# A change to a kernel

A Trainium2 kernel in raw Bass. Each change is traced through the code before it is run; then its result is given, and at the end why.

## The inputs

From the reference program:

~~~python
kernel_name = 'mk_adj_preln_d1_adj_256_38f256'
_drawn_inputs = setup_inputs
def setup_inputs(seed: int = 0):
    np.random.seed(seed)
    _w = jnp.asarray
    def _rec_inputs():
        import jax
        import jax.numpy as jnp
        _gk = jax.random.key(seed)
        x = -0.0005207 + 1.001 * jax.random.normal(jax.random.fold_in(_gk, 1), (8192, 256), jnp.float32)
        _w = (1.0 + jnp.arange(8192, dtype=jnp.float32)) ** -0.5
        _w = _w / _w.mean()
        _pij = jnp.clip(0.000488281 * _w[:, None] * _w[None, :], 0.0, 1.0)
        _a = jax.random.uniform(jax.random.fold_in(_gk, 2), (8192, 8192)) < _pij
        _a = jnp.logical_or(_a, jnp.eye(8192, dtype=bool))
        _af = _a.astype(jnp.float32)
        adj = _af
        return x, adj
    x, adj = _rec_inputs()
    def _L0_gnn_setup():
        import jax, jax.numpy as jnp
        import numpy as np
        N = 8192
        F = 256
        NEG_INF = -9000000000000000.0
        ALPHA = 0.2
        THRESH = 1e-06
        key = jax.random.key(seed)
        k1, k2, k3, k4 = jax.random.split(key, 4)
        x = jax.random.normal(k1, (N, F), jnp.float32)
        h0 = jax.random.normal(k2, (N, F), jnp.float32)
        limit = float(np.sqrt(6.0 / (2 * F + 1)) * 1.414)
        a = jax.random.uniform(k3, (2 * F, 1), jnp.float32, -limit, limit)
        temp = jnp.zeros((5,), jnp.float32)
        adj = jax.random.bernoulli(k4, 0.005, (N, N)).astype(jnp.float32)
        adj = jnp.maximum(adj, jnp.eye(N, dtype=jnp.float32))
        return {'x': x, 'h0': h0, 'a': a, 'temp': temp, 'adj': adj, 'l': 1}
    _L0_gnn_all = _L0_gnn_setup()
    _L0_gnn_in = {k: v for k, v in _L0_gnn_all.items() if k in ('h0', 'a', 'temp', )}
    del _L0_gnn_all
    return {
        "x": x,
        "adj": adj,
        "L0_gnn_h0": _L0_gnn_in["h0"],
        "L0_gnn_a": _L0_gnn_in["a"],
        "L0_gnn_temp": _L0_gnn_in["temp"],
    }
def setup_inputs(seed=0):
    import zlib
    import numpy as np
    out = dict(_drawn_inputs(seed))
    spreads = {'L0_gnn_temp': (0.0, 0.8)}
    factors = {}
    for name, (base, spread) in spreads.items():
        noise = np.random.default_rng([zlib.crc32(name.encode()), seed]).standard_normal(out[name].shape)
        drawn = base * np.exp(spread * noise) if base else spread * noise
        out[name] = jnp.asarray(drawn.astype(out[name].dtype))
    for name, factor in factors.items():
        out[name] = (out[name] * factor).astype(out[name].dtype)
    return out
~~~

## The kernel

This version passes the check below. Parts that the changes do not touch are left out, as marked.

~~~python
import concourse.bass as bass
from concourse import mybir
from contextlib import ExitStack
fp32 = mybir.dt.float32
i32 = mybir.dt.int32
bf16 = mybir.dt.bfloat16
ALU = mybir.AluOpType
ACT = mybir.ActivationFunctionType
AX = mybir.AxisListType
def adj_preln_kernel(nc, x, adj, h0, a, temp, out):
    N, F = x.shape
    P = 128
    NT = N // P
# ... lines 14 to 16 left out
    HALF = N // 2
    NG = NT // GT
    NS = NT - 1
    CW = 1024
    CB = CW // P
    CP = N // CW // 2
# ... lines 23 to 25 left out
    HEAD = 8
    KG = 4
    KC0 = KR + 2
    RING = 4
    FW = 512
    NB = N // FW
    EMPTY = float(-2 ** (NB + 8))
    J0 = float(127 * FW - 1)
    OUT = float(2 * N)
# ... lines 35 to 41 left out
    with ctx:
# ... lines 43 to 48 left out
        haug_d = nc.dram_tensor("haug_d", (N, AUG), fp32).ap()
        feat_d = nc.dram_tensor("feat_d", (N, F), fp32).ap()
        f2_d = nc.dram_tensor("f2_d", (NT, P), fp32).ap()
        dense_d = nc.dram_tensor("dense_d", (N, F), fp32).ap()
        pt_d = nc.dram_tensor("pt_d", (NT, P, N), fp32).ap()
        sc_d = nc.dram_tensor("sc_d", (P, N), fp32).ap()
# ... lines 55 to 63 left out
        INVZ = sb("INVZ", [P, NT])
# ... lines 65 to 81 left out
        ZQ = sb("ZQ", [P, NT, 2])
        CTL = sb("CTL", [1, NT, 2], i32)
        ARR = sb("ARR", [1, NT], i32)
        kcc = sb("kcc", [1, 2])
        FLG = sb("FLG", [1, NT])
        LIST = sb("LIST", [1, NT], i32)
        COUNT = sb("COUNT", [1, 1], i32)
        R = sb("R", [P, 6 * CW + 2 * CB * AUG + AUG])
        W2 = sb("W2", [P, 2, N])
        X = R[:, 0:2 * GT * F].rearrange("p (u b f) -> p u b f", u=2, b=GT)
        HO = 2 * GT * F
        H = R[:, HO:HO + 2 * GT * AUG].rearrange("p (u b f) -> p u b f", u=2, b=GT)
# ... lines 94 to 101 left out
        F2B = W2[:, 1, :]
# ... lines 103 to 106 left out
        RINGS = [(R[:] if v < 2 else W2F)[:, (v % 2) * KF:(v % 2 + 1) * KF].rearrange("p (k f) -> p k f", k=KS1) for v in range(RING)]
        XR, H0R, FR, OR = (W2F[:, 2 * KF + i * RING * F:2 * KF + (i + 1) * RING * F].rearrange("p (v f) -> p v f", v=RING) for i in range(4))
        RWR = W2F[:, 2 * KF + 4 * RING * F:2 * KF + 4 * RING * F + RING * P].rearrange("p (v e) -> p v e", v=RING)
        TR = W2F[:, 2 * KF + 4 * RING * F + RING * P:2 * KF + 4 * RING * F + RING * P + 2 * F].rearrange("p (u f) -> p u f", u=2)
        SG = sb("SG", [P, 2, N], bf16)
# ... lines 112 to 157 left out
        IDT = sb("IDT", [P, RING], i32)
        IDR = sb("IDR", [P, RING, KR], i32)
        WSR = sb("WSR", [P, RING, KR])
# ... lines 161 to 183 left out
        ksm = sb("ksm", [1, 8])
        back = sb("back", [1, NT])
        ONE_R = sb("ONE_R", [1, NT])
        lkey = sb("lkey", [1, 3, NT])
# ... lines 188 to 208 left out
        class Steps:
            def __init__(self, eng, s, base, per):
                self.eng, self.s, self.base, self.per, self.k = eng, s, base, per, 0
            def mark(self, ins):
                self.k += 1
                ins.then_inc(self.s, 1)
            def need(self):
                self.eng.wait_ge(self.s, self.base + self.k)
            def __call__(self, ins):
                self.mark(ins)
                self.need()
            def end(self):
                assert self.k == self.per, self.k
# ... lines 222 to 238 left out
        f2_stored = sem("f2_stored")
# ... lines 240 to 244 left out
        f2b_loaded = sem("f2b_loaded")
        sg_ready = [[sem(f"sg_ready{u}{h}") for h in range(2)] for u in range(2)]
# ... lines 247 to 253 left out
        def at_least(eng, s, v):
            if not (isinstance(v, int) and v <= 0):
# ... lines 256 to 258 left out
        def signs(act, t, q, u, h):
            act.wait_ge(adj_loaded[u][h], 16 * q + 16)
            nc.scalar.activation(SG[:, u, half(h)], W2[:, u, half(h)], ACT.Sign, scale=2.0 ** 100,
                                 bias=ABOVE[:], accum_out=DEG[:, u, h:h + 1]).then_inc(sg_ready[u][h], 1)
            if h == 0:
                nc.scalar.mul(SDG[:, u], ident[:], DROP[:, bass.ds(t + 1, 1)]).then_inc(self_ready, 1)
        def fold(pe, t, q, u, b0, b1):
# ... lines 266 to 268 left out
            for b in range(b0, b1):
                if b % (NB // 2) == 0:
                    pe.wait_ge(sg_ready[u][b // (NB // 2)], q + 1)
# ... lines 272 to 278 left out
        def prepare_sync(sp):
            sp.dma_start(SELF[:], adj.rearrange("a b -> (a b)")[0:N * N:N + 1].rearrange("(t p) -> p t", p=P), allow_slow_non_contiguous=True).then_inc(diag_loaded, 16)
            sp.dma_start(a_row[:], a.rearrange("f one -> one f").broadcast_to([P, 2 * F])).then_inc(consts_loaded, 16)
            sp.dma_start(temp_b[:], temp.rearrange("(one k) -> one k", one=1).broadcast_to([P, 5])).then_inc(consts_loaded, 16)
# ... lines 283 to 293 left out
        def prepare_gpsimd(pool):
# ... lines 295 to 301 left out
            nc.gpsimd.memset(ONE_R[:], 1.0)
# ... lines 303 to 310 left out
            nc.gpsimd.memset(FLG[:, 0:1], 0.0)
            nc.gpsimd.memset(CTL[:, 0], 1)
# ... lines 313 to 321 left out
            nc.gpsimd.iota(OFFS[:].rearrange("one (g s) -> one g s", s=FW // P), pattern=[[0, NT * P // FW], [-P, FW // P]], base=FW - P, channel_multiplier=0).then_inc(tri_set, 1)
# ... lines 323 to 325 left out
            nc.gpsimd.memset(SLOTW[:, KC - 1:KC], float(2 - KC))
            nc.gpsimd.affine_select(out=TRI[:], in_=TRI[:], compare_op=ALU.is_gt, fill=0.0, base=0,
                                    pattern=[[1, P]], channel_multiplier=-1)
            nc.gpsimd.iota(back[:], pattern=[[-1, NT]], base=NT, channel_multiplier=0, allow_small_or_imprecise_dtypes=True)
# ... lines 330 to 371 left out
        def prepare_vector(dve):
            step = Steps(dve, prep_step, 0, 4 + 10 * NG)
# ... lines 374 to 386 left out
            def norm(g):
                u = g % 2
                dve.wait_ge(sqrt_made, g + 1)
                step(nc.vector.reciprocal(sm[:, u, 2], sm[:, u, 1]))
                step(nc.vector.tensor_tensor(sm[:, u, 3], sm[:, u, 2], sm[:, u, 0], ALU.mult))
                step(nc.vector.tensor_tensor(sm[:, u, 2], sm[:, u, 3], sm[:, u, 1], ALU.add))
                step(nc.vector.reciprocal(sm[:, u, 3], sm[:, u, 2]))
# ... lines 394 to 396 left out
            def dots(g, b0, b1):
# ... lines 398 to 400 left out
                else:
                    step.need()
                for b in range(b0, b1):
                    for k, (col, w) in enumerate(((COL_F1, a_row[:, 0:F]), (COL_F2, a_row[:, F:2 * F]))):
                        ins = nc.vector.scalar_tensor_tensor(jnk[:, 2 * (b - b0) + k], H[:, u, b, 0:F], 1.0, w, ALU.mult, ALU.mult,
                                                             accum_out=H[:, u, b, col:col + 1])
# ... lines 407 to 415 left out
            for b in range(NB):
                nc.vector.tensor_scalar_mul(FOLD[:, b], ident[:], float(2 ** (b + 8)))
# ... lines 418 to 423 left out
            step(nc.vector.reciprocal(coe[:], one_m[:]))
# ... lines 425 to 427 left out
            for g in range(NG):
# ... lines 429 to 434 left out
                if g == 0:
                    own = Steps(dve, self_step, 0, 2)
                    dve.wait_ge(diag_loaded, 16)
                    own(nc.vector.tensor_scalar(SELF[:], SELF[:], 0.0, None, ALU.is_gt))
                    own(nc.vector.tensor_scalar(SELF2[:], SELF[:], 2 * NEG, -NEG, ALU.mult, ALU.add))
                    nc.vector.tensor_tensor(DROP[:], DROP[:], SELF[:], ALU.mult).then_inc(drop_set, 1)
                    own.end()
            step.end()
            dve.wait_ge(h_done[1], NG // 2)
            step = Steps(dve, self_step, 2, 4)
# ... lines 445 to 448 left out
            step(nc.vector.tensor_scalar(SELF2[:], SELF[:], 2.0, float(-N), ALU.mult, ALU.add))
            step.end()
# ... lines 451 to 471 left out
        NCH = N // FW
# ... lines 473 to 496 left out
        s1_step = sem("s1_step")
        s2_step = sem("s2_step")
        s3_step = sem("s3_step")
        def turns(eng, body, head, stop, last, between=None):
            for t in range(head):
                body(t, t // 2, t % 2, lambda l: 0 <= t - l < NS)
# ... lines 503 to 507 left out
            for t in range(stop, last):
                body(t, t // 2, t % 2, lambda l: 0 <= t - l < NS)
        def earlier(t, q, u, l):
            return t - l, q - (l + 1 - u) // 2, (u + l) % 2
        def slots_of(eng, t):
            return eng.value_load(CTL[0:1, bass.ds(t, 1), 0:1].rearrange("a b c -> a (b c)"), min_val=1, max_val=KS1)
        def arrival_of(eng, t):
            return eng.value_load(CTL[0:1, bass.ds(t, 1), 1:2].rearrange("a b c -> a (b c)"), min_val=16, max_val=16 * KS1 * NT)
        def gather_slots(pool, t, g, ids, table, w, arrived, **limit):
            slots = slots_of(pool, t)
            def one(k):
# ... lines 519 to 522 left out
            def some(k):
                for i in range(k, k + KG):
                    one(i)
# ... lines 526 to 541 left out
                        if i == k:
                            do(i)
                        else:
                            with eng.If(slots > i + 1):
                                do(i)
                    if k + KG < KR:
                        some(k + KG)
            some(KG)
        def diagonals(act, t, u, weights, begun, done):
            slots = slots_of(act, t)
            def one(k):
                nc.scalar.mul(DG[:, u, k], ident[:], weights[:, k:k + 1])
            first_slots(act, slots, one)
            act.drain().then_inc(begun, 1)
            other_slots(act, slots, one)
            act.drain().then_inc(done, 1)
        def first_products(pe, slots, u, g):
            nc.tensor.matmul(ACCS[u], ZB[:], COLS[:, 0:F], start=True, stop=False)
            first_slots(pe, slots, lambda k: nc.tensor.matmul(ACCS[u], DG[:, u, k], g[:, k, 0:F], start=False, stop=False))
        def other_products(pe, slots, u, g, rw, done):
            other_slots(pe, slots, lambda k: nc.tensor.matmul(ACCS[u], DG[:, u, k], g[:, k, 0:F], start=False, stop=False))
            nc.tensor.matmul(ACCS[u], rw, g[:, KR, 0:F], start=False, stop=True).then_inc(done, 1)
        with nc.Block() as block:
            @block.sync
# ... lines 566 to 576 stand in the diff
                            sp.wait_ge(prod_ready, 3)
                        else:
                            at_least(sp, feat_made, ts - 1)
                        sp.dma_start(HTS[:, us], haug_d[bass.ds(ts * P + P, P), :]).then_inc(own_h_loaded[us], 16)
                    if 0 <= t < NT if isinstance(t, int) else True:
                        at_least(sp, turned0, t - 1)
                        sp.dma_start(SCB[:, u], sc_d[:, bass.ds(t * P, P)]).then_inc(scb_loaded[u], 16)
                    if 0 <= t - 3 < NT if isinstance(t, int) else True:
                        sp.wait_ge(ptb_ready, t - 2)
                        sp.dma_start(pt_d[0, :, bass.ds(t * P - 3 * P, P)], PTB[:, 1 - u]).then_inc(ptb_kept[1 - u], 16)
                    if live(4):
                        ts, qs, us = earlier(t, q, u, 4)
                        sp.wait_ge(feat_made, ts + 1)
                        sp.dma_start(feat_d[bass.ds(ts * P + P, P), :], FTS[:, us]).then_inc(feat_kept[us], 16)
                    if live(-4):
                        for h in range(2):
                            sp.wait_ge(sg_ready[u][h], q + 2)
                            sp.dma_start(W2[:, u, half(h)], adj[bass.ds(t * P + 5 * P, P), half(h)]).then_inc(adj_loaded[u][h], 16)
                sp.wait_ge(f2_copied, 1)
                sp.dma_start(f2_d, f2t[:]).then_inc(f2_stored, 16)
                for w in range(2):
                    sp.sem_inc(ptb_kept[w], 16)
                sp.wait_ge(f2_stored, 16)
                f2_row = f2_d.rearrange("t p -> (t p)").rearrange("(one n) -> one n", one=1)
# ... lines 601 to 612 left out
                for h in range(2):
                    sp.wait_ge(sg_ready[0][h], 1)
# ... lines 615 to 618 left out
                for h in range(2):
                    sp.wait_ge(sg_ready[1][h], 1)
# ... lines 621 to 624 left out
                turns(sp, body, 4, NS - 5, NS + 4)
                sp.wait_ge(feat0_made, 1)
                sp.dma_start(feat_d[0:P, :], FTS[:, 1]).then_inc(feat0_kept, 16)
                for u in range(2):
                    sp.wait_ge(feat_kept[u], 16 * ((NS + 1 - u) // 2))
# ... lines 630 to 632 left out
            def _(act):
                prepare_scalar(act)
                def weights(t, q, u):
                    act.wait_ge(top_ready, t + 1)
                    nc.scalar.activation(WS[:, u], SCR[:, u], ACT.Exp, bias=msm[:, u, 1:2],
                                         accum_out=msm[:, u, 2:3]).then_inc(w_made, 1)
                    act.wait_ge(w_made, t + 1)
                    nc.scalar.activation(WQ[:], WS[:, u], ACT.Square, accum_out=msm[:, u, 3:4])
# ... lines 641 to 646 left out
                    nc.scalar.copy(ZQ[:, bass.ds(t + 1, 1)].rearrange("p a k -> p (a k)"), msm[:, u, 2:4]).then_inc(lists_kept, 1)
# ... lines 648 to 652 left out
                def weigh0(j, n, w):
                    act.wait_ge(scb_loaded[w], 16 * n + 16)
                    nc.scalar.activation(SCB[:, w], SCB[:, w], ACT.Exp, bias=M0[:, 17:18], accum_out=ZB0[:, bass.ds(j, 1)]).then_inc(sq0_made, 1)
                    act.wait_ge(sq0_made, 2 * j + 1)
                    nc.scalar.activation(SQB, SCB[:, w], ACT.Square, accum_out=QB0[:, bass.ds(j, 1)]).then_inc(sq0_made, 1)
# ... lines 658 to 686 left out
                with act.Fori(1, NS // 2 - 1) as q:
                    for u in range(2):
                        body(2 * q + u, q, u, True)
                first_half(NS - 3, NS // 2 - 1, 0)
                signs(act, NS - 1, NS // 2, 0, 1)
                with act.Fori(NS // 2 - 1, NS // 2 + 1) as q:
                    for u in range(2):
                        body(2 * q + u, q, u, False)
                body(NS + 1, NS // 2 + 1, 0, False)
                keep0(NT - 1, NT // 2 - 1, 1)
            @block.gpsimd
            def _(pool):
                prepare_gpsimd(pool)
                def body(t, q, u, live):
                    pool.wait_ge(ctl_ready, t + 1)
                    pool.wait_ge(prod_ready, t + 1)
                    gather_slots(pool, t + 1, G[:, u], IDS[:, u], haug_d, AUG, gathered[u], bounds_check=N - 1, oob_is_err=False)
                    pool.wait_ge(tail_ready, t + 1)
                    pool.sem_inc(tail_begun, 1)
                    gather_tail(pool, G[:, u], IDT[:, u:u + 1], haug_d, AUG, gathered[u], bounds_check=N - 1, oob_is_err=False)
                turns(pool, body, 0, NS - 1, NS)
            @block.tensor
            def _(pe):
# ... lines 710 to 762 left out
                pe.sem_inc(prod_ready, 2)
                for u in range(2):
                    pe.wait_ge(h_done[u], NG // 2)
                nc.tensor.transpose(BUILD[0][0:NT, 0:P], F2[:], ident[:]).then_inc(f2_turned, 1)
                nc.tensor.matmul(ACC0, ZB[:], COLS[:, 0:F], start=True, stop=False)
                pe.wait_ge(f2_copied, 1)
                build(0, 1)
                edges(0, 0)
                build(1, NCH // 2)
                fold(pe, 1, 0, 1, 0, NB)
                build(NCH // 2, NCH // 2 + 2)
                edges(1, 1)
                build(NCH // 2 + 2, NCH)
                fold(pe, 2, 1, 0, 0, NB)
                fold(pe, 3, 1, 1, 0, NB // 2)
                with pe.Fori(1, NS // 2 - 1) as q:
                    for u in range(2):
                        body(2 * q + u, q, u, lambda l: True)
                for t in range(NS - 3, NS + 3):
                    body(t, t // 2, t % 2, lambda l: 0 <= t - l < NS)
                nc.tensor.matmul(ACC0, ZB[:], COLS[:, 0:F], start=False, stop=True).then_inc(acc0_ready, 1)
            @block.vector
            def _(dve):
                prepare_vector(dve)
# ... lines 787 to 792 stand in the diff
                    tc, qc, uc = earlier(t, q, u, 3)
                    kk = K if isinstance(t, int) and t < HEAD else KL
                    per = 29 + 4 * (kk > 16)
                    A_ = Steps(dve, s1_step, t * 33 if kk > 16 else t * 29 + 4 * HEAD, per)
                    B_, C_ = (Steps(dve, s_, t_ * n_, n_) for s_, t_, n_ in ((s2_step, tb, 4), (s3_step, tc, 7)))
                    m, s = msm[:, ub], msm[:, uc]
                    col = bass.ds(t + 1, 1)
                    cb, cc = bass.ds(tb + 1, 1), bass.ds(tc + 1, 1)
                    deg, want, n, neq, n_all, D, pre, left, end = (cnt[:, i:i + 1] for i in range(9))
                    invz, q_z, coef = (s[:, i:i + 1] for i in range(4, 7))
                    ke, kb = KE[:, u:u + 1], KE[:, ub:ub + 1]
                    scr = SCR[:, ub, 0:K]
                    if on:
                        dve.wait_ge(folded, t + 1)
                        tt(deg, DEG[:, u, 0:1], DEG[:, u, 1:2], ALU.add).then_inc(deg_taken, 1)
                    if on:
                        A_.mark(mx(FOUND[:, 0:8], KP[u]))
                    if on_b:
                        dve.wait_ge(gathered[ub], arrival_of(dve, tb + 1))
                        ts(M24[:], IOTAK, kb, G[:, ub, KR, COL_F2:COL_F2 + 1], ALU.is_equal, ALU.mult)
                        tt(U[:], G[:, ub, 0:KR, COL_F2], MASKD[:, ub], ALU.mult).then_inc(parts_ready, 1)
                    if on:
                        A_.need()
                        dve.wait_ge(deg_taken, t + 1)
                        ts(want, deg, SELF2[:, col], HOLD[:, col], ALU.subtract, ALU.max)
                        swap(KB[:, 0], FOUND[:, 0:8], KP[u], EMPTY).then_inc(keys_taken[u], 1)
# ... lines 819 to 829 stand in the diff
                            A_.mark(swap(KB[:, 1], FOUND[:, 8:16], KB[:, 0], EMPTY))
                            A_.need()
# ... lines 832 to 837 stand in the diff
                            A_.need()
                    if on:
                        A_.mark(nc.vector.tensor_copy(KI[:, 0:kk], FOUND[:, 0:kk]))
# ... lines 841 to 846 stand in the diff
                        A_.mark(ts(KS[:, 0:kk], KI[:, 0:kk], 9, None, ALU.arith_shift_right))
# ... lines 848 to 853 stand in the diff
                    if on:
                        A_.need()
                        ts(NCODE[:, 0:kk], KS[:, 0:kk], -1.0, -2.0 ** (NB - 1), ALU.mult, ALU.add)
                        A_.mark(ts(CODES[:, 0:kk], KS[:, 0:kk], 2.0 ** (NB - 1), None, ALU.add))
# ... lines 858 to 872 stand in the diff
                    if on_c:
                        C_.need()
                        C_.mark(stt(coef, SW[:, cc], invz, coef, ALU.mult, ALU.add))
                    if on:
                        A_.need()
                        A_.mark(ts(E9[:, 0:2 * kk], BITS[:, 0:2 * kk].bitcast(i32), 23, 9,
                                   ALU.logical_shift_right, ALU.logical_shift_left))
                    if on:
                        A_.need()
                        tt(TWO[:, 0:kk], E9[:, kk:2 * kk], E9[:, 0:kk], ALU.is_lt)
                        A_.mark(tt(JK[:, 0, 0:2 * kk].rearrange("p (e k) -> p e k", e=2), E9[:, 0:2 * kk].rearrange("p (e k) -> p e k", e=2),
                                   CI[:, 0:kk].rearrange("p (e k) -> p e k", e=1).broadcast_to([P, 2, kk]), ALU.add))
                    if on:
                        A_.need()
                        A_.mark(tt(JK[:, 0, kk:2 * kk], JK[:, 0, kk:2 * kk], TWO[:, 0:kk], ALU.mult))
                    if on:
                        A_.need()
                    if on_c:
                        C_.need()
                        dve.wait_ge(own_h_loaded[uc], 16 * qc + 16 + 16 * uc)
                        C_.mark(ts(T0[:], HTS[:, uc, 0:F], coef, None, ALU.mult))
                    if on:
                        A_.mark(mx(TOPR[:, 0:8], JK[:, 0, 0:2 * kk]))
                        A_.need()
                    if on_c:
                        C_.need()
                        dve.wait_ge(prod_ready, tc + 3)
                        C_.mark(stt(T0[:], ACCS[uc], invz, T0[:], ALU.mult, ALU.add))
                    if on_b:
                        dve.wait_ge(w_spread, tb + 1)
                        stt(JNKW[:], IOTAK, kb, SPW, ALU.is_equal, ALU.mult, accum_out=WE[:, cb]).then_inc(we_made, 1)
                    if on:
                        A_.mark(swap(JK[:, 1, 0:2 * kk], TOPR[:, 0:8], JK[:, 0, 0:2 * kk], 0.0))
                        A_.need()
                    if on_c:
                        C_.need()
                        at_least(dve, feat_kept[uc], 16 * qc)
                        C_.mark(ts(FTS[:, uc], T0[:], -THRESH, THRESH, ALU.max, ALU.min))
                    if on:
                        A_.mark(mx(TOPR[:, 8:16], JK[:, 1, 0:2 * kk]))
                        A_.need()
                    if on_c:
                        C_.need()
                        tt(FTS[:, uc], T0[:], FTS[:, uc], ALU.subtract).then_inc(feat_made, 1)
                    if on:
                        if kk > 16:
                            A_.mark(swap(JK[:, 0], TOPR[:, 8:16], JK[:, 1], 0.0))
                            A_.need()
                        if kk > 16:
                            A_(mx(TOPR[:, 16:24], JK[:, 0]))
                        A_(ts(TOP[:], TOPR[:], J0, 0.0, ALU.subtract, ALU.max))
                        A_(stt(VAL[:], TOP[:], 0.0, ONES_K[:], ALU.is_gt, ALU.mult, accum_out=n))
                        A_(stt(neq, n, 2.0, want, ALU.mult, ALU.not_equal))
                        A_.mark(stt(n_all, neq, DENSE, n, ALU.mult, ALU.add))
                        A_.mark(stt(ED[:, 0:K], TOP[:], 1.0 + OUT, VAL[:], ALU.subtract, ALU.mult))
                        A_.need()
                        ts(RC[:], NEGD[:], n_all, 0.0, ALU.add, ALU.max).then_inc(counts_ready, 1)
                        ts(PENM[:, u], VAL[:], 2 * NEG, -NEG, ALU.mult, ALU.add)
                        if on_b:
                            dve.wait_ge(lists_kept, tb + 1)
                        ts(IDS[:, u], ED[:, 0:KR], OUT, None, ALU.add)
                        dve.wait_ge(sums_made, t + 1)
                        A_(stt(JNKD[:], SUMS[:, 0:KC], float(P), SLOTW[:], ALU.is_gt, ALU.mult, accum_out=D))
                        A_.mark(ts(CTL[0:1, col, 0], D[0:1], 1.0, None, ALU.add))
                        A_.mark(stt(JNKP[:, 0:KC - 1], IOTAE[:, 0:KC - 1], D, SUMS[:, KC + 1:2 * KC], ALU.is_equal, ALU.mult, accum_out=pre))
                        ts(FLG[0:1, col], SUMS[0:1, KC - 1:KC], float(P), None, ALU.is_gt)
                        A_.mark(ts(left, n_all, D, 0.0, ALU.subtract, ALU.max))
                        A_.need()
                        dve.sem_inc(ctl_ready, 1)
                        A_.mark(ts(AGE[:], IOTAE[:], pre, None, ALU.is_ge))
                        A_.mark(tt(end, pre, left, ALU.add))
                        A_.mark(tt(ED[:, K + 1:K + 2], pre, D, ALU.subtract))
                        A_.need()
                        stt(RE[:, u], IOTAE[:], end, AGE[:], ALU.is_lt, ALU.mult).then_inc(edges_ready, 1)
                        A_.mark(stt(kcc[:, u:u + 1], D[0:1], 1.0, kcc[:, u:u + 1], ALU.add, ALU.add))
                        ts(MASKD[:, u], IOTAE[:, 0:KR], D, None, ALU.is_lt)
                        A_.need()
                        ts(CTL[0:1, col, 1], kcc[:, u:u + 1], 16.0, None, ALU.mult)
                        dve.wait_ge(spread, t + 1)
                        A_.mark(ts(ke, SPR[:, K + 1:K + 2], -1.0, PIDX[:], ALU.mult, ALU.add))
                        A_.mark(ts(ROWE[:, col], SPR[:, K:K + 1], 0.0, None, ALU.add))
                        A_.need()
                        A_(stt(JNKV[:], IOTAK, ke, SPR[:, 0:K], ALU.is_equal, ALU.mult, accum_out=VE[:]))
                        ts(IDT[:, u:u + 1], VE[:], OUT, None, ALU.add).then_inc(tail_ready, 1)
                        if on_b:
                            dve.wait_ge(rw_ready, tb + 1)
                        ts(RT[:, u], IOTA1[:], ROWE[:, col], None, ALU.is_equal)
                        A_.end()
                    if on_b:
                        B_.end()
                    if on_c:
                        C_.end()
                top0 = Steps(dve, self_step, 6, 2)
                def leak0(c0, c1):
                    for c in range(c0, c1):
                        dve.wait_ge(sc_made, c + 1)
                        stt(SC0[c % NSC], SC0[c % NSC], ALPHA, SC0[c % NSC], ALU.mult, ALU.max).then_inc(sc_leaky, 1)
                        dve.wait_ge(sc_leaky, 2 * c + 1)
                        nc.vector.reduce_max(M0[:, c:c + 1], SC0[c % NSC], AX.X).then_inc(sc_leaky, 1)
                    if c1 == NCH:
                        dve.wait_ge(sc_leaky, 2 * NCH)
                        top0(nc.vector.reduce_max(M0[:, 16:17], M0[:, 0:NCH], AX.X))
                        top0.mark(nc.vector.tensor_scalar_mul(M0[:, 17:18], M0[:, 16:17], -1.0))
                        top0.need()
                        dve.sem_inc(top0_ready, 1)
                for t in range(HEAD):
                    body(t, t // 2, t % 2, lambda l: 0 <= t - l < NS)
                    if t < 2:
                        leak0(t * NCH // 2, (t + 1) * NCH // 2)
                nc.vector.memset(TOPR[:, KL:K], 0.0)
                with dve.Fori(HEAD // 2, NS // 2) as q:
                    for u in range(2):
# ... lines 985 to 1016 stand in the diff
        sgn_ready = sem("sgn_ready")
        lr_ready = sem("lr_ready")
        a_free = sem("a_free")
        hb_loaded = [sem(f"hb_loaded{u}") for u in range(2)]
        mm_done = [sem(f"mm_done{u}") for u in range(2)]
        sc_ready = sem("sc_ready")
        att_step = sem("att_step")
        max_ready = sem("max_ready")
        max_parts = sem("max_parts")
        pc_ready = sem("pc_ready")
        sq_done = sem("sq_done")
        tp_done = [sem(f"tp_done{u}") for u in range(2)]
        pt_ready = [sem(f"pt_ready{u}") for u in range(2)]
        pt_stored = [sem(f"pt_stored{u}") for u in range(2)]
        pt_free = [sem(f"pt_free{u}") for u in range(2)]
        acc_ready = sem("acc_ready")
        acc_free = sem("acc_free")
        d_step = sem("d_step")
        feat_ready = sem("feat_ready")
        feat_stored = sem("feat_stored")
        feat_free = sem("feat_free")
        haug_c = haug_d.rearrange("(c b p) f -> c p b f", b=CB, p=P)
        feat_c = feat_d.rearrange("(c b p) f -> c p b f", b=CB, p=P)
        def rows_of(dram, d, w):
            return dram[bass.ds(d * P, P), 0:w]
        def each_dense(eng, body):
            count = eng.value_load(COUNT[0:1, 0:1], min_val=0, max_val=NT - 1)
            with eng.If(count > 0):
                with eng.Fori(0, count) as n:
                    body(n)
            with eng.Else():
                eng.nop()
        def tile_of(eng, n):
            return eng.value_load(LIST[0:1, bass.ds(n, 1)], min_val=0, max_val=NT - 1)
        SGD = SG[:, 0, 0:2 * CW].rearrange("p (u c) -> p u c", u=2)
        SQJ = SG[:, 1, 0:2 * CW].rearrange("p (u c) -> p u c", u=2)
        def chunk(buf, c2, u):
            return buf[:, bass.ds((2 * c2 + u) * CW, CW)]
        def ahead(eng, n, begin, end):
            begin(0, 0)
            with eng.Fori(0, CP - 1) as c2:
                begin(c2, 1)
                end(c2, 0)
                begin(c2 + 1, 0)
                end(c2, 1)
            begin(CP - 1, 1)
            end(CP - 1, 0)
            end(CP - 1, 1)
        with nc.Block() as block:
            @block.sync
            def _(sp):
# ... lines 1068 to 1073 stand in the diff
                    sp.dma_start(HT, haug_d[bass.ds(d * P, P), :]).then_inc(ht_loaded, 16)
                    with sp.Fori(0, CP) as c2:
                        for u in range(2):
                            sp.wait_ge(mm_done[u], n * CP + c2 + 1)
                            sp.dma_start(HB[:, u], haug_c[bass.ds(2 * c2 + u, 1)].rearrange("c p b f -> (c p) b f")).then_inc(hb_loaded[u], 16)
# ... lines 1079 to 1085 stand in the diff
                    for c2 in range(CP):
                        for u in range(2):
                            act.wait_ge(att_step, 2 * (n * CP + c2) + u + 1)
                            act.wait_ge(a_loaded, 2 * CP * (16 * n + 16))
                            nc.scalar.activation(SGD[:, u], chunk(A, c2, u), ACT.Sign, scale=2.0 ** 100, bias=ABOVE[:]).then_inc(sgn_ready, 1)
                    act.wait_ge(max_ready, n + 1)
                    def score(c2, u):
                        nc.scalar.activation(SC[:, u], chunk(A, c2, u), ACT.Identity, bias=F1[:, bass.ds(d, 1)]).then_inc(sc_ready, 1)
                    def weigh(c2, u):
                        cc = n * CP + c2
                        act.wait_ge(tp_done[u], cc + 1)
                        act.wait_ge(lr_ready, 2 * cc + u + 1)
                        nc.scalar.activation(PC[:, u], SC[:, u], ACT.Exp,
                                             bias=dsm[:, 1:2], accum_out=Zc[:, bass.ds(2 * c2 + u, 1)]).then_inc(pc_ready, 1)
                        act.wait_ge(pc_ready, 2 * cc + u + 1)
                        nc.scalar.activation(SQJ[:, u], PC[:, u], ACT.Square,
                                             accum_out=Qc[:, bass.ds(2 * c2 + u, 1)]).then_inc(sq_done, 1)
                    ahead(act, n, score, weigh)
                    act.drain().then_inc(a_free, 1)
# ... lines 1105 to 1111 stand in the diff
                    dve.sem_inc(pt_ready[u], 1)
                dve.sem_inc(acc_free, 1)
                dve.sem_inc(feat_free, 1)
                def body(n):
                    d = tile_of(dve, n)
# ... lines 1117 to 1122 stand in the diff
                            nc.vector.reduce_max(Mc[:, bass.ds(2 * c2 + u, 1)], chunk(A, c2, u), AX.X)
                    dve.drain().then_inc(max_parts, 1)
                    dve.wait_ge(max_parts, n + 1)
                    step = Steps(dve, d_step, n * 13, 13)
                    step(nc.vector.reduce_max(dsm[:, 10:11], Mc[:], AX.X))
                    step(nc.vector.tensor_scalar(dsm[:, 11:12], F1[:, bass.ds(d, 1)], dsm[:, 10:11], None, ALU.add))
                    step(nc.vector.scalar_tensor_tensor(dsm[:, 0:1], dsm[:, 11:12], ALPHA, dsm[:, 11:12], ALU.mult, ALU.max))
                    nc.vector.tensor_scalar_mul(dsm[:, 1:2], dsm[:, 0:1], -1.0).then_inc(max_ready, 1)
                    def leak(c2, u):
                        dve.wait_ge(sc_ready, 2 * (n * CP + c2) + u + 1)
                        nc.vector.scalar_tensor_tensor(SC[:, u], SC[:, u], ALPHA, SC[:, u], ALU.mult, ALU.max).then_inc(lr_ready, 1)
                    def turned(c2, u):
                        cc = n * CP + c2
                        dve.wait_ge(pt_free[u], cc + 1)
                        dve.wait_ge(tp_done[u], cc + 2)
                        nc.vector.tensor_copy(PT[:, u], TP[u][:]).then_inc(pt_ready[u], 1)
                    ahead(dve, n, leak, turned)
                    dve.wait_ge(sq_done, (n + 1) * 2 * CP)
                    step(nc.vector.reduce_sum(dsm[:, 2:3], Zc[:], AX.X))
                    step(nc.vector.reciprocal(dsm[:, 3:4], dsm[:, 2:3]))
                    step(nc.vector.reduce_sum(dsm[:, 4:5], Qc[:], AX.X))
                    step(nc.vector.tensor_tensor(dsm[:, 5:6], dsm[:, 4:5], dsm[:, 3:4], ALU.mult))
                    step(nc.vector.scalar_tensor_tensor(dsm[:, 6:7], dsm[:, 5:6], 0.5, dsm[:, 3:4], ALU.mult, ALU.mult))
                    nc.vector.tensor_copy(INVZ[:, bass.ds(d, 1)], dsm[:, 3:4])
# ... lines 1147 to 1153 left out
                    step.end()
# ... lines 1155 to 1198 left out
        def out_steps(step, acc, xr, fr, h0r, invz, rows, s, t, o, products=None):
# ... lines 1200 to 1213 left out
        OWN = 2 * KF + 4 * RING * F + RING * P + 2 * F
        PTR = W2F[:, OWN:OWN + RING * P].rearrange("p (v e) -> p v e", v=RING)
        TD, OD0 = (W2F[:, OWN + RING * P + i * F:OWN + RING * P + (i + 1) * F] for i in range(2))
# ... lines 1217 to 1227 left out
        t2_loaded = [sem(f"t2_loaded{v}") for v in range(RING)]
        staged = sem("staged")
        gathered2 = [sem(f"gathered2{v}") for v in range(RING)]
# ... lines 1231 to 1238 left out
        out_kept = [sem(f"out_kept{v}") for v in range(RING)]
        S0A, S1A = SELF, SELF2
        def ring_turns(eng, body, rounds, lag):
            for t in range(RING * rounds):
                body(t, 0, t, lambda l: 0 <= t - l < NT)
            with eng.Fori(rounds, NT // RING) as r:
                for v in range(RING):
                    body(RING * r + v, r, v, lambda l: True)
            for t in range(NT, NT + lag):
                body(t, t // RING, t % RING, lambda l: 0 <= t - l < NT)
        def ring_earlier(t, r, v, l):
            return t - l, r - (l + RING - 1 - v) // RING, (v - l) % RING
        with nc.Block() as block:
            @block.sync
            def _(sp):
                def body(t, r, v, live):
                    if live(0):
                        sp.wait_ge(out_made, t - 3 + RING)
# ... lines 1257 to 1260 left out
                    if live(3):
                        ts_, rs, vs = ring_earlier(t, r, v, 3)
                        if isinstance(ts_, int) and ts_ == 0:
                            sp.sem_inc(out_kept[vs], 16)
                        else:
                            sp.wait_ge(out_made, ts_ + 1 + RING)
# ... lines 1267 to 1293 left out
                for v in range(RING):
                    sp.wait_ge(out_kept[v], 16 * (NT // RING))
                each_dense(sp, place)
            @block.scalar
            def _(act):
                def body(t, r, v, live):
                    act.wait_ge(staged, t + 1)
                    act.wait_ge(prod2_ready, t - 1 + RING)
# ... lines 1302 to 1311 left out
            def _(pe):
                def body(t, r, v, live):
# ... lines 1314 to 1317 left out
                    pe.wait_ge(out_made, t - 1 + RING)
                    pe.wait_ge(gathered2[v], pe.value_load(ARR[0:1, bass.ds(t, 1)], min_val=16, max_val=16 * KS1 * NT))
# ... lines 1320 to 1335 left out
                pe.sem_inc(prod2_ready, RING)
# ... lines 1337 to 1341 left out
            def _(dve):
                def coefs():
                    step = Steps(dve, s4_step, 0, 5)
# ... lines 1345 to 1347 left out
                    step(nc.vector.scalar_tensor_tensor(S1A[:], S1A[:], coe[:, 1:2], INVZ[:], ALU.add, ALU.mult))
                    step(nc.vector.tensor_tensor(SW[:], S1A[:], SW[:], ALU.mult))
                    step(nc.vector.tensor_tensor(S0A[:], S0A[:], SW[:], ALU.add))
                    step.end()
                def stage(t, v):
                    dve.wait_ge(prod2_ready, t - 3 + RING)
                    nc.vector.tensor_scalar(RWR[:, v], IOTA1[:], ROWE[:, bass.ds(t, 1)], WE[:, bass.ds(t, 1)], ALU.is_equal, ALU.mult)
                    nc.vector.tensor_scalar(IDR[:, v], IDX[:, bass.ds(t, 1)].rearrange("p a k -> p (a k)"), float(N - 1), None, ALU.min)
                    nc.vector.tensor_scalar(IDT[:, v:v + 1], JT[:, bass.ds(t, 1)], float(N - 1), None, ALU.min)
                    nc.vector.tensor_copy(WSR[:, v], WGT[:, bass.ds(t, 1)].rearrange("p a k -> p (a k)")).then_inc(staged, 1)
                def finish(t, r, v):
                    step = Steps(dve, s4_step, t * 2 + 5, 2)
                    first = isinstance(t, int) and t == 0
# ... lines 1361 to 1365 left out
                    dve.wait_ge(prod2_ready, t + 1 + RING)
                    step.need()
# ... lines 1368 to 1371 left out
                    step.end()
                def body(t, r, v, live):
                    if live(0):
                        stage(t, v)
                    if isinstance(t, int) and t == 1:
                        coefs()
                    if isinstance(t, int) and t == 3:
# ... lines 1379 to 1381 left out
                def dense(n):
                    d = tile_of(dve, n)
                    step = Steps(dve, e_step, n * 7, 7)
                    nc.vector.tensor_copy(dsm[:, 3:4], INVZ[:, bass.ds(d, 1)])
# ... lines 1386 to 1392 left out
                    step.end()
                dve.sem_inc(acc2_free, 1)
                dve.sem_inc(out_made, RING)
# ... lines 1396 to 1417 left out
~~~

## The check

Each version is built for the chip and then run in the instruction-level simulator with its race detector on. The run must end, and the outputs must be finite and agree with the reference within bounds. A version can fail by a data race, a semaphore race, a deadlock, NaN or inf, wrong values, a read of memory that it has not written, or a refusal by the build. The simulator fills memory that was never written with NaN and refuses most reads of bytes that still belong to an earlier tile.

## Change 1, to the kernel above

~~~diff
--- before.py
+++ after.py
@@ -566,11 +566,6 @@
             def _(sp):
                 prepare_sync(sp)
                 def body(t, q, u, live):
-                    if isinstance(t, int) and t == NS - 2:
-                        for h in range(2):
-                            sp.wait_ge(sg_ready[1][h], NS // 2)
-                        sp.wait_ge(f2_stored, 16)
-                        sp.dma_start(F2B, f2_d.rearrange("t p -> (t p)").rearrange("(one n) -> one n", one=1).broadcast_to([P, N])).then_inc(f2b_loaded, 16)
                     if live(2):
                         ts, qs, us = earlier(t, q, u, 2)
                         if isinstance(ts, int) and ts == 1:
@@ -787,6 +782,49 @@
                 IOTAK = IOTAE[:, 0:K]
                 ts, tt, stt = nc.vector.tensor_scalar, nc.vector.tensor_tensor, nc.vector.scalar_tensor_tensor
                 mx, swap = nc.vector.max, nc.vector.match_replace
+                L_ = Steps(dve, s1_step, NS * 29 + 4 * HEAD, 10 + 2 * (NT // 8))
+                def arrivals(i):
+                    if i == 0:
+                        L_.mark(ts(lkey[:, 0], CTL[:, :, 0], 16.0, None, ALU.mult))
+                    elif i <= 4:
+                        w, a_, b_ = RING << (i - 1), 1 - i % 2, i % 2
+                        L_.need()
+                        nc.vector.tensor_copy(lkey[:, b_, 0:w], lkey[:, a_, 0:w])
+                        L_.mark(tt(lkey[:, b_, w:], lkey[:, a_, w:], lkey[:, a_, 0:NT - w], ALU.add))
+                    else:
+                        L_.need()
+                        L_.mark(nc.vector.tensor_copy(ARR[:], lkey[:, 0]))
+                def flagged(i):
+                    if i == 0:
+                        L_.mark(stt(lkey[:, 0], FLG[:], 0.0, ONE_R[:], ALU.is_gt, ALU.mult, accum_out=ksm[:, 3:4]))
+                    else:
+                        L_.need()
+                        nc.vector.tensor_copy(COUNT[:], ksm[:, 3:4])
+                        L_.mark(tt(lkey[:, 1], lkey[:, 0], back[:], ALU.mult))
+                def pick(i):
+                    a_, b_ = 1 - i % 2, i % 2
+                    L_.need()
+                    L_.mark(mx(lkey[:, 2, 8 * i:8 * i + 8], lkey[:, a_]))
+                    L_.need()
+                    L_.mark(swap(lkey[:, b_], lkey[:, 2, 8 * i:8 * i + 8], lkey[:, a_], 0.0))
+                def listed(i):
+                    if i == 0:
+                        L_.need()
+                        L_.mark(ts(lkey[:, 0], lkey[:, 2], -1.0, float(NT), ALU.mult, ALU.add))
+                    else:
+                        L_.need()
+                        L_.mark(ts(LIST[:], lkey[:, 0], float(NT - 1), None, ALU.min))
+                def aside(t, i):
+                    if isinstance(t, int) and t >= NS:
+                        i += 8 * (t - NS)
+                        if i < 6:
+                            arrivals(i)
+                        elif i < 8:
+                            flagged(i - 6)
+                        elif i < 16:
+                            pick(i - 8)
+                        elif i < 18:
+                            listed(i - 16)
                 def body(t, q, u, live):
                     on, on_b, on_c = (live(l) for l in (0, 2, 3))
                     tb, qb, ub = earlier(t, q, u, 2)
@@ -819,11 +857,13 @@
                         dve.wait_ge(keys_taken[u], q + 1)
                     if on_b:
                         ts(SCR[:, ub, K:K + 1], SSELF[:, cb], 0.0, None, ALU.add)
+                    aside(t, 0)
                     if on:
                         A_.mark(mx(FOUND[:, 8:16], KB[:, 0]))
                     if on_b:
                         dve.wait_ge(moved, tb + 1)
                         B_.mark(ts(scr, MOV[:, 0:K], F1[:, cb], None, ALU.add))
+                    aside(t, 1)
                     if on:
                         A_.need()
                         if kk > 16:
@@ -832,6 +872,7 @@
                     if on_b:
                         B_.need()
                         B_.mark(stt(scr, scr, ALPHA, scr, ALU.mult, ALU.max))
+                    aside(t, 2)
                     if on:
                         if kk > 16:
                             A_.mark(mx(FOUND[:, 16:24], KB[:, 1]))
@@ -841,6 +882,7 @@
                     if on_b:
                         B_.need()
                         B_.mark(tt(scr, scr, PENM[:, ub], ALU.min))
+                    aside(t, 3)
                     if on:
                         A_.need()
                         ts(CI[:, 0:kk], KI[:, 0:kk], FW - 1, None, ALU.bitwise_and)
@@ -848,6 +890,7 @@
                     if on_b:
                         B_.need()
                         B_.mark(nc.vector.reduce_max(m[:, 0:1], SCR[:, ub], AX.X))
+                    aside(t, 4)
                     if on_c:
                         dve.wait_ge(sums_ready, tc + 1)
                         C_.mark(nc.vector.reciprocal(invz, s[:, 2:3]))
@@ -858,15 +901,18 @@
                     if on_b:
                         B_.need()
                         nc.vector.tensor_scalar_mul(m[:, 1:2], m[:, 0:1], -1.0).then_inc(top_ready, 1)
+                    aside(t, 5)
                     if on_c:
                         C_.need()
                         C_.mark(stt(q_z, s[:, 3:4], invz, invz, ALU.mult, ALU.mult))
+                    aside(t, 6)
                     if on:
                         A_.need()
                         A_.mark(tt(CODES[:, kk:2 * kk], CODES[:, 0:kk], NCODE[:, 0:kk], ALU.bitwise_and))
                     if on_c:
                         C_.need()
                         C_.mark(stt(coef, q_z, -0.5, one_m[:, 2:3], ALU.mult, ALU.add))
+                    aside(t, 7)
                     if on:
                         A_.need()
                         A_.mark(nc.vector.tensor_copy(BITS[:, 0:2 * kk], CODES[:, 0:2 * kk]))
@@ -985,32 +1031,19 @@
                         body(2 * q + u, q, u, lambda l: True)
                 for t in range(NS - 1, NS + 3):
                     body(t, t // 2, t % 2, lambda l: 0 <= t - l < NS)
-                step = Steps(dve, s3_step, NS * 7, 11 + 2 * (NT // 8) + NT // RING)
+                L_.end()
+                step = Steps(dve, s3_step, NS * 7, 8)
                 dve.wait_ge(lists_kept, NS)
                 dve.wait_ge(sq0_made, 2 * NT)
                 step.mark(nc.vector.reduce_sum(ZQ[:, 0, 0:1], ZB0[:], AX.X))
                 step(nc.vector.reduce_sum(ZQ[:, 0, 1:2], QB0[:], AX.X))
                 nc.vector.reciprocal(INVZ[:], ZQ[:, :, 0])
-                step(ts(lkey[:, 1], CTL[:, :, 0], 16.0, None, ALU.mult))
                 step(tt(ROWS[:], ZQ[:, :, 1], INVZ[:], ALU.mult))
                 step(nc.vector.scalar_tensor_tensor(ROWS[:], ROWS[:], 0.5, INVZ[:], ALU.mult, ALU.mult))
                 dve.wait_ge(ht0_loaded, 16)
                 dve.wait_ge(acc0_ready, 1)
                 dve.wait_ge(feat_kept[1], 16 * (NS // 2))
                 feat_steps(step, ACC0, HT0, INVZ[:, 0:1], ROWS[:, 0:1], M0[:, 0:1], T0[:], FTS[:, 1]).then_inc(feat0_made, 1)
-                for r in range(1, NT // RING):
-                    step(tt(lkey[:, 1, RING * r:RING * r + RING], lkey[:, 1, RING * r:RING * r + RING],
-                            lkey[:, 1, RING * (r - 1):RING * r], ALU.add))
-                nc.vector.tensor_copy(ARR[:], lkey[:, 1])
-                step(stt(lkey[:, 0], FLG[:], 0.0, ONE_R[:], ALU.is_gt, ALU.mult, accum_out=ksm[:, 3:4]))
-                nc.vector.tensor_copy(COUNT[:], ksm[:, 3:4])
-                step(tt(lkey[:, 1], lkey[:, 0], back[:], ALU.mult))
-                for i in range(NT // 8):
-                    a_, b_ = 1 - i % 2, i % 2
-                    step(mx(lkey[:, 2, 8 * i:8 * i + 8], lkey[:, a_]))
-                    step(swap(lkey[:, b_], lkey[:, 2, 8 * i:8 * i + 8], lkey[:, a_], 0.0))
-                step(ts(lkey[:, 0], lkey[:, 2], -1.0, float(NT), ALU.mult, ALU.add))
-                ts(LIST[:], lkey[:, 0], float(NT - 1), None, ALU.min)
                 step.end()
         a_loaded = sem("a_loaded")
         ht_loaded = sem("ht_loaded")
@@ -1068,6 +1101,7 @@
                 def body(n):
                     d = tile_of(sp, n)
                     sp.wait_ge(a_free, n + 1)
+                    sp.dma_start(F2B, f2_d.rearrange("t p -> (t p)").rearrange("(one n) -> one n", one=1).broadcast_to([P, N])).then_inc(f2b_loaded, 16)
                     for c in range(2 * CP):
                         sp.dma_start(A[:, c * CW:(c + 1) * CW], adj[bass.ds(d * P, P), c * CW:(c + 1) * CW]).then_inc(a_loaded, 16)
                     sp.wait_ge(feat_free, n + 1)
@@ -1079,7 +1113,6 @@
                 each_dense(sp, body)
             @block.scalar
             def _(act):
-                act.wait_ge(f2b_loaded, 16)
                 act.sem_inc(a_free, 1)
                 def body(n):
                     d = tile_of(act, n)
@@ -1105,7 +1138,6 @@
                 each_dense(act, body)
             @block.vector
             def _(dve):
-                dve.wait_ge(f2b_loaded, 16)
                 for u in range(2):
                     dve.sem_inc(att_step, 1)
                     dve.sem_inc(pt_free[u], 1)
@@ -1117,6 +1149,7 @@
                     with dve.Fori(0, CP) as c2:
                         for u in range(2):
                             cc = n * CP + c2
+                            dve.wait_ge(f2b_loaded, 16 * n + 16)
                             dve.wait_ge(sgn_ready, 2 * cc + u + 1)
                             nc.vector.scalar_tensor_tensor(chunk(A, c2, u), SGD[:, u], NEG, chunk(F2B, c2, u), ALU.mult, ALU.min).then_inc(att_step, 1)
                             dve.wait_ge(att_step, 2 * cc + u + 3)
~~~

### Trace

1. The hunks, in order, with N = 8192, P = 128, NT = 64, NS = 63, RING = 4, HEAD = 8:
   - Sync, first block: at t = NS - 2 the two waits on `sg_ready[1][h]`, the wait on `f2_stored` and the load of `F2B` (`W2[:, 1, :]`) go.
   - Vector: `L_` on `s1_step`, plus `arrivals`, `flagged`, `pick`, `listed` and `aside`, touching `lkey`, `CTL`, `FLG`, `ksm`, `ARR`, `COUNT` and `LIST`.
   - Eight `aside(t, 0..7)` calls in `body`.
   - Vector, block tail: `L_.end()`; the `s3_step` count becomes 8; the lkey/ARR/COUNT/LIST work goes, including a `step(ts(lkey[:, 1], ...))` between the `INVZ` reciprocal and `ROWS`.
   - Dense sync: `F2B` is loaded per dense tile.
   - Dense scalar and vector: the opening `f2b_loaded` waits go; vector gains a wait for `16 * n + 16` in its loop.

2. Do the removed `sg_ready` and `f2_stored` waits leave the new `F2B` load unordered? The load now sits in a later `nc.Block()`, and sync itself still executes `sp.wait_ge(f2_stored, 16)` in the first block. The signs that read `W2[:, 1]` belong to the scalar engine's stream of that earlier block. The old dense code already read and wrote across this block edge (`A`, `LIST`). Nothing printed breaks here.

3. Base of `L_`: `NS * 29 + 4 * HEAD` = 1827 + 32 = 1859. `A_` at t = 62 has base 62 * 29 + 32 = 1830 and 29 marks, ending at 1859, which agrees. In turns 63, 64 and 65 `on` is false (`live(0)` needs t < 63), so `A_` adds nothing there. Marks of `L_`: arrivals 6, flagged 2, pick 8 * 2 = 16, listed 2, total 26. The declared `10 + 2 * (NT // 8)` is 26, so `L_.end()` holds.

4. Which turns run the asides? The tail loop is t = 62..65. At t = 63, i = 0..7 (arrivals and flagged); at t = 64, i = 8..15 (pick 0..7); at t = 65, i = 16 and 17 (listed), the rest nothing. Inside `Fori`, t is not an int, so they are skipped.

5. Values of `arrivals`. i = 0 writes `lkey[:, 0]` = 16 * slots. i = 1: w = 4, from row 0 to row 1. i = 2: w = 8, from 1 to 0. i = 3: w = 16, from 0 to 1. i = 4: w = 32, from 1 to 0. Shifts of 4, 8, 16 and 32 give each entry the sum of its own round and all the rounds behind it at stride 4, as the old serial loop did. i = 5 copies row 0 to `ARR`. The unmarked `tensor_copy` of the head precedes the marked `tt` in the same strict FIFO, and the next `L_.need()` waits for that `tt`. This is the form of `ts(NCODE...)` followed by marked `CODES`.

6. Are `CTL` and `FLG` complete at t = 63? Columns 1..63 are written in turns 0..62. At t = 62, `A_.mark(ts(CTL[0:1, col, 0], ...))` and the unmarked `FLG` write are followed by `A_.need()` on later marks. Column 0 comes from the gpsimd memsets. `back` and `ONE_R` also come from `prepare_gpsimd`; the lines ordering its end against vector are left out, though `SLOTW`, written just before `back`, is already read by vector at t = 0.

7. `flagged(0)` writes `lkey[:, 0]` with no `L_.need()` after the `ARR` copy that reads it. Is that a hazard? It is write-after-read on one engine. The copy was queued first, with the `q_z` instruction of `C_` between them, so its stream reads ahead of any write of the later one. The Trainium skill's VectorE page names stale reads after writes, not this order. It stays a weak doubt about the detector.

8. `pick(0)` reads row 1 (a_ = 1) after `need`, written by `flagged(1)`, then swaps into row 0. `pick(7)` reads row 0 and writes row 1. `listed(0)` waits, reads row 2 and writes row 0; `listed(1)` waits and writes `LIST`. `COUNT` is copied from `ksm[:, 3:4]` after `L_.need()` on the accumulating instruction. These close.

9. The `s3_step` count. The old count is 11 + 16 + 16 = 43. Removed: 1 (`lkey` scale), 15 (rounds), 2 (flag, key), 16 (picks), 1 (negate) = 35. 43 - 35 = 8, so the assertion should hold.

10. What else did the removed steps do? The sequence is now:
    - `step(nc.vector.reduce_sum(ZQ[:, 0, 1:2], ...))`, marked and waited;
    - `nc.vector.reciprocal(INVZ[:], ZQ[:, :, 0])`, with no mark and no wait;
    - `step(tt(ROWS[:], ZQ[:, :, 1], INVZ[:], ALU.mult))`.

    `Steps.__call__` marks the instruction it is given and waits afterwards, so this wait falls behind the read. Before the change, `step(ts(lkey[:, 1], CTL[:, :, 0], ...))` stood between the two: its increment came from an instruction behind the reciprocal in the FIFO, and waiting on it ordered the `INVZ` write before the `ROWS` read.

11. Does anything else order them? Values of `s3_step`: base 441, then 443 after both sums. No wait is issued between the reciprocal and the `tt`. `dve.wait_ge(ht0_loaded, 16)` and the others come two steps later. `INVZ` is [128, 64] fp32, written in full and read in full by the very next instruction. The Trainium skill's VectorE page (the DRAIN section) says that the drain is no visibility fence and that a same-engine read-after-write without a semaphore was measured stale in the tail columns. There is neither a wait nor an intervening instruction here. This is an unordered write and read of the same SBUF bytes on every schedule.

12. Dense block. The load of `F2B` for tile n follows `sp.wait_ge(a_free, n + 1)`. Scalar raises `a_free` after the scores of tile n - 1, which wait on `max_ready`, itself behind vector's last `F2B` read. Vector waits for `16 * n + 16`, and only one such load is in flight, so the count is exact. Scalar reads `A`, not `F2B`, so dropping its wait costs nothing. No cycle appears: the load waits only on `a_free`, whose first increment is unconditional.

13. Weighing. The counts, the prefix sums and the moved load all hold. The write-after-read of step 7 is only a doubt. The certain fault is the read of `INVZ` by the `ROWS` product directly behind the unmarked reciprocal, since the lkey step that carried its wait is gone. It lies in the first block's tail, on every run, before any dense work. The forecast is that the race detector reports a data race on `INVZ`.

Verdict before the run: it fails with a data race (chance of passing: 4 in 100).

### Result

The version failed with a data race.

~~~text
RaceCondition: Single-core race (core 0)
WRITE(lkey) without proper synchronization with prior op READ(lkey) which is DVE instruction #4223, but this WRITE is only synchronized with DVE instructions through #4221.
Prior Instruction I-5092 : DVE TensorCopy wait:S[s1_step]>=1864 out=[dt.int32@ARR_set:[[64, 1], [1, 64]]] in=[dt.float32@lkey_set:[[192, 1], [1, 64]]]  update:S[s1_step]++1
Current Instruction I-5095 : DVE TensorScalarPtr out=[dt.float32@lkey_set:[[192, 1], [1, 64]], dt.float32@ksm_set+3:[[8, 1], [1, 1]]] in=[dt.float32@FLG_set:[[64, 1], [1, 64]], 0, dt.float32@ONE_R_set:[[64, 1], [1, 64]]] op0=AluOpType.is_gt reverse0=False op1=AluOpType.mult reverse1=False apply_transpose=False is_tensor_scalar_addr=False is_scalar_tensor_tensor=True is_tensor_tensor_scan=False negate_second_output=False  update:S[s1_step]++1
~~~

## Trying a fix

Step 7 named the hazard: the I-5092 `ARR` copy reads `lkey[:, 0]`, and I-5095, the FLG instruction of `flagged(0)`, overwrites it without waiting. It needs `L_.need()` for the copy's mark. Steps 10 and 11 found the same slip at `INVZ`; its reciprocal needs a step, making the count 9.

~~~diff
--- before.py
+++ after.py
@@ -797,4 +797,5 @@
                 def flagged(i):
                     if i == 0:
+                        L_.need()
                         L_.mark(stt(lkey[:, 0], FLG[:], 0.0, ONE_R[:], ALU.is_gt, ALU.mult, accum_out=ksm[:, 3:4]))
                     else:
@@ -1033,10 +1034,10 @@
                     body(t, t // 2, t % 2, lambda l: 0 <= t - l < NS)
                 L_.end()
-                step = Steps(dve, s3_step, NS * 7, 8)
+                step = Steps(dve, s3_step, NS * 7, 9)
                 dve.wait_ge(lists_kept, NS)
                 dve.wait_ge(sq0_made, 2 * NT)
                 step.mark(nc.vector.reduce_sum(ZQ[:, 0, 0:1], ZB0[:], AX.X))
                 step(nc.vector.reduce_sum(ZQ[:, 0, 1:2], QB0[:], AX.X))
-                nc.vector.reciprocal(INVZ[:], ZQ[:, :, 0])
+                step(nc.vector.reciprocal(INVZ[:], ZQ[:, :, 0]))
                 step(tt(ROWS[:], ZQ[:, :, 1], INVZ[:], ALU.mult))
                 step(nc.vector.scalar_tensor_tensor(ROWS[:], ROWS[:], 0.5, INVZ[:], ALU.mult, ALU.mult))
~~~

The added wait is for 1859 + 6 = 1865, which the `ARR` copy itself brings, so it cannot deadlock and leaves the total of 26 marks alone. The reciprocal's own step orders `INVZ` before `ROWS` and raises the `s3_step` total from 8 to 9. Every other reuse of a `lkey` row has a `need` between. The remaining risk is in left-out lines around `F2B` in the dense block or another user of `s3_step`. Chance of passing: 88 in 100.

The patched version passed the check.

The run confirms that the two added waits and the count of 9 satisfy the check; the patched version was not run on a chip. `L_.need()` supplies the missing order before row 0 is overwritten and gives up only queueing that instruction ahead of the copy's completion. The reciprocal's `step` mends `INVZ`, but no run tested either hunk alone. The moved work and the per-tile `F2B` load stay as the change set them.

## Why change 1 failed

By the message's own rule, the write must be synchronized with the earlier DVE read; queue order does not count. In the passing kernel, `ARR` was copied from `lkey[:, 1]` while the flag `stt` wrote the other row, and a `step` wait preceded row 1's reuse. The run does not show whether this order would do harm on a chip: the stale results that the Trainium skill's VectorE page reports are of same-engine reads after writes, and this is a write after a read.

The trace in hindsight. The outcome was reached by a wrong cause: steps 10 and 11 decided it on `INVZ`, while the message names `lkey`. Step 7 found the exact pair and then let it go: "its stream reads ahead of any write of the later one" is no ordering for the checker. Step 13 is false in "only a doubt" and in treating `INVZ` as the fault that decides the run; `lkey` is met first, at t = 63. The `INVZ` read straight after an unwaited write is a sound second finding that the failing run did not reach, and no run showed it alone. Step 6 left the end of the gpsimd setup to left-out lines; the pass raised no objection there.

To carry over. When serial work on a reused buffer is moved into slots between other chains and its result row changes, check for each overwrite that a wait covers the last read of that row. A wait on another chain's semaphore covers the queue only up to the instruction marked there, not what was issued after it, and on VectorE queue order alone does not satisfy this checker.
